# A change to a kernel

A Trainium2 kernel in raw Bass. Each change is traced through the code before it is run; then its result is given, and at the end why.

## The inputs

From the reference program:

~~~python
kernel_name = 'mk_seq_preln_d1_jaxref_r2_728c2d'
_drawn_inputs = setup_inputs
def setup_inputs(seed: int=0):
    np.random.seed(seed)
    _w = jnp.asarray
    def _L0_attn_setup():
        import jax, jax.numpy as jnp
        import numpy as np
        FP32_EPS = 1.1920929e-07
        def rms_norm(x):
            return x * jax.lax.rsqrt(jnp.mean(x * x, axis=-1, keepdims=True) + FP32_EPS)
        key = jax.random.key(seed)
        k1, k2, k3, k4 = jax.random.split(key, 4)
        n_embd, n_qkv = (512, 512)
        B, T = (4, 4096)
        def casted_init(k, out_f, in_f):
            s = 3.0 ** 0.5 * in_f ** (-0.5)
            return jax.random.uniform(k, (out_f, in_f), jnp.float32, -s, s)
        return {'x': jax.random.normal(k1, (B, T, n_embd), jnp.float32), 'w_qkv': casted_init(k2, 3 * n_qkv, n_embd), 'w_swiglu': casted_init(k3, 2 * n_embd, n_qkv), 'w_out': casted_init(k4, n_embd, n_embd)}
    _L0_attn_in = _L0_attn_setup()
    def _L0_ffn_setup():
        import jax, jax.numpy as jnp
        import numpy as np
        E = 8
        K = 2
        B, S, H = (4, 1024, 512)
        key = jax.random.key(seed)
        k1, k2, k3 = jax.random.split(key, 3)
        hidden_states = jax.random.normal(k1, (B, S, H), dtype=jnp.float32)
        weight = jax.random.normal(k2, (E, H, H), dtype=jnp.float32) * 0.02
        bias = jnp.zeros((E, H), dtype=jnp.float32)
        router_weight = jax.random.normal(k3, (E, H), dtype=jnp.float32) * 0.01
        router_bias = jnp.zeros((E,), dtype=jnp.float32)
        return {'hidden_states': hidden_states, 'weight': weight, 'bias': bias, 'router_weight': router_weight, 'router_bias': router_bias}
    _L0_ffn_in = _L0_ffn_setup()
    _d = {'L0_attn_x': _L0_attn_in['x'], 'L0_attn_w_qkv': _L0_attn_in['w_qkv'], 'L0_attn_w_swiglu': _L0_attn_in['w_swiglu'], 'L0_attn_w_out': _L0_attn_in['w_out'], 'L0_ffn_weight': _L0_ffn_in['weight'], 'L0_ffn_bias': _L0_ffn_in['bias'], 'L0_ffn_router_weight': _L0_ffn_in['router_weight'], 'L0_ffn_router_bias': _L0_ffn_in['router_bias']}
    _x0 = _d['L0_attn_x']
    _d['L0_attn_x'] = jax.random.normal(jax.random.fold_in(jax.random.key(seed), 1), (8, 1024, 512), dtype=_x0.dtype)
    del _x0
    return _d
def setup_inputs(seed=0):
    import zlib
    import numpy as np
    out = dict(_drawn_inputs(seed))
    spreads = {'L0_ffn_bias': (0.0, 0.1), 'L0_ffn_router_bias': (0.0, 0.1)}
    factors = {'L0_attn_w_qkv': 2.906}
    for name, (base, spread) in spreads.items():
        noise = np.random.default_rng([zlib.crc32(name.encode()), seed]).standard_normal(out[name].shape)
        drawn = base * np.exp(spread * noise) if base else spread * noise
        out[name] = jnp.asarray(drawn.astype(out[name].dtype))
    for name, factor in factors.items():
        out[name] = (out[name] * factor).astype(out[name].dtype)
    return out
~~~

## The kernel

This version passes the check below. Parts that the changes do not touch are left out, as marked.

~~~python
import numpy as np
import concourse.bass as bass
from concourse import mybir
from contextlib import ExitStack
T = 64
H = 512
E = 8
GROUPS = [29, 23, 12]
LN_EPS = 1e-05
RMS_EPS = 1.1920929e-07
Q1 = 1.0 + RMS_EPS
Q0 = LN_EPS * RMS_EPS
MAGIC = 12582912.0
HALF = 0.5 - 1.0 / 256.0
def build_program(nc, x, wq, wk, wv, wu, wg, wo, wm, bm, wr, br, consts, out):
    f32, f32r = mybir.dt.float32, mybir.dt.float32r
    bf16, u32, i32 = mybir.dt.bfloat16, mybir.dt.uint32, mybir.dt.int32
    ALU = mybir.AluOpType
    ACT = mybir.ActivationFunctionType
    AX = mybir.AxisListType
    NG = len(GROUPS)
    G0 = [sum(GROUPS[:g]) for g in range(NG)]
    NTS = [2 * n + E - 1 for n in GROUPS]
    J0 = [sum(NTS[:g]) for g in range(NG)]
    NJ = sum(NTS)
# ... lines 26 to 29 left out
    wmv = wm.rearrange("e (k p) n -> e p k n", p=128)
    slots = [wk, wv, wq, wg, wu, wo]
    x1d = nc.dram_tensor("x1_scratch", [T * 128, H], f32).ap()
    x1v = x1d.rearrange("(t p) h -> t p h", p=128)
    x2d = [nc.dram_tensor(f"x2_scratch{g}", [GROUPS[g] * 128, H], f32).ap() for g in range(NG)]
    ysd = [nc.dram_tensor(f"y_scratch{g}", [NTS[g] * 128, H], f32).ap() for g in range(NG)]
    ixd = [nc.dram_tensor(f"index_scratch{g}", [NTS[g] * 128, 1], i32).ap() for g in range(NG)]
    ctx = ExitStack()
    with ctx:
        def sb(name, shape, dt=f32):
            return ctx.enter_context(nc.sbuf_tensor(name, shape, dt))
        def sem(name):
            return ctx.enter_context(nc.semaphore(name))
        R = sb("R", [128, E * 4096], f32r)
        F = sb("F", [128, 6 * 512], f32r)
        B = sb("B", [128, 29 * 512])
# ... lines 46 to 48 left out
        X = [blk(0), blk(1), blk(2)]
        XS, WT, KVT, EQT, DD = blk(3), blk(4), blk(5), blk(6), blk(7)
        CW, CKV, TH_, S1 = blk(8), blk(9), blk(10), blk(11)
        XX = [blk(12 + n) for n in range(4)]
        X1 = [blk(16), blk(17)]
        X2 = [blk(18), blk(19)]
        X2T = blk(20)
        ST = [blk(21, 4), blk(25, 4)]
        BB = blk(0, 8)
        XG = [blk(8 + n) for n in range(4)]
        YO = [blk(21 + n) for n in range(3)]
        CX = [blk(24 + n) for n in range(3)]
        CA = [blk(12 + n) for n in range(3)]
        CB = [blk(15 + n) for n in range(3)]
        def fr(n):
            return F[:, n * 512:(n + 1) * 512], Ff[:, n * 512:(n + 1) * 512]
        def w3(slot, part, k, lo=0, n=512):
            at = slot * 4096 + part * 2048 + k * 512 + lo
            return R[:, at:at + n]
        junk = sb("junk", [128, 512], bf16)
        ident = sb("ident", [128, 128])
        ones = sb("ones", [128, 128])
        wrs = sb("wrs", [128, 4, E])
        brs = sb("brs", [128, E])
        revf = sb("revf", [128, E])
        seg = sb("seg", [128, E, max(GROUPS)], bf16)
        zt = sb("zt", [128, max(NTS)], i32)
        tok = sb("tok", [128, max(GROUPS)], i32)
        trib = sb("trib", [128, 128], bf16)
        oneb = sb("oneb", [128, 128], bf16)
        eoff = sb("eoff", [128, max(NTS)])
        mh = sb("mh", [128, 2])
        NSR = 8
# ... lines 82 to 96 left out
        L = sb("L", [128, E, T])
        pos = sb("pos", [128, 2, T], u32)
        pot = sb("pot", [128, 2, T], u32)
        idx = sb("idx", [128, NJ], u32)
        etw = sb("etw", [128, NJ], i32)
        etb = sb("etb", [128, NJ], i32)
        names = ["pK", "pV", "pQ", "pG", "pU", "pO", "pX", "pH"]
        pK, pV, pQ, pG, pU, pO, pX, pH = [
            ctx.enter_context(nc.psum_tensor(n, [128, 512], f32)) for n in names]
        done = {}
# ... lines 107 to 110 left out
        def add(q, label, i, waits, fn):
            count[q] += 1
            done[label, i] = (esem[q], count[q])
            plans[q].append((waits, fn, esem[q], 1))
        dsem = {}
        def dma(q, label, i, ring, waits, fn, n=1):
            key = (label, i % ring)
            s, c = dsem.get(key, (None, 0))
            if s is None:
                s = sem(f"d_{label}_{i % ring}")
            c += 16 * n
            dsem[key] = (s, c)
            done[label, i] = (s, c)
            plans[q].append((waits, fn, s, 16))
        def play(q, e):
            for waits, fn, s, step in plans[q]:
# ... lines 127 to 134 left out
                for ins in (r if isinstance(r, list) else [r]):
                    ins.then_inc(s, step)
        chainsem = sem("s_chain")
        chain = [0]
        def link(e, ins):
            chain[0] += 1
            ins.then_inc(chainsem, 1)
            e.wait_ge(chainsem, chain[0])
        v, a, p, pe = nc.vector, nc.scalar, nc.gpsimd, nc.tensor
        cons = [(ident[:, :], consts["ident"]), (trib[:, :], consts["tri"]), (oneb[:, :], consts["oneb"]),
                (revf[:, :], consts["rev"]), (seg[:, :, :], consts["seg"]), (tok[:, :], consts["tok"]),
                (eoff[:, :], consts["jrow"]),
                (wrs[:, :, :], wr.rearrange("(k p) e -> p k e", p=128)),
                (brs[:, :], br.rearrange("(a e) -> a e", a=1).broadcast_to([128, E]))]
        def load_x(i):
            dma("S", "x", i, 3, [("xs", i - 3), ("xx", i - 3), ("stat", i - 3)],
                lambda e: e.dma_start(X[i % 3], xd[i]))
        def load_w(c, src):
            dma("S", "w", c, 2, [("whi", c - 2), ("wlo", c - 2)],
                lambda e: e.dma_start(ST[c % 2].rearrange("p (k n) -> p k n", k=4), src))
        def split_w(c, slot, waits):
            add("A", "whi", c, [("w", c)] + waits,
                lambda e: a.activation(R[:, slot * 4096:slot * 4096 + 2048], ST[c % 2], ACT.Copy))
            add("V", "wlo", c, [("w", c), ("whi", c)] + waits,
                lambda e: v.tensor_tensor(R[:, slot * 4096 + 2048:slot * 4096 + 4096], ST[c % 2],
                                          Rf[:, slot * 4096:slot * 4096 + 2048], ALU.subtract))
# ... lines 161 to 178 left out
        def stat(i):
            r = i % NSR
            def f(e):
                link(e, v.bn_stats(bst[:, :], X[i % 3]))
                link(e, v.bn_aggr(mv[:, r, :], bst[:, :]))
                v.tensor_scalar(nm[:, r:r + 1], mv[:, r, 0:1], -1.0, None, ALU.mult)
                v.tensor_scalar(pa[:, r, 0:1], mv[:, r, 1:2], LN_EPS, None, ALU.add)
                return v.tensor_scalar(pa[:, r, 1:2], mv[:, r, 1:2], Q1, Q0, ALU.mult, ALU.add)
            add("V", "stat", i, [("x", i), ("xs", i - NSR), ("xx", i - NSR)], f)
        def pool_x(i):
            r = i % NSR
            add("P", "pr", i, [("stat", i), ("mh", 0)],
# ... lines 191 to 195 left out
            add("P", "xx", i, [("r1", i), ("x1", i - 4)],
                lambda e: p.tensor_scalar(XX[i % 4], X[i % 3], nm[:, r:r + 1], r1[:, r:r + 1], ALU.add, ALU.mult))
        def transposes(dst, src):
            for k in range(4):
                ins = pe.transpose(dst[:, k * 128:(k + 1) * 128], src[:, k * 128:(k + 1) * 128], ident[:, :])
            return ins
        def pe_x(i):
            add("E", "XT", i, [("const", 0), ("xs", i), ("xl", i - 1), ("lg", i - 5)],
                lambda e: transposes(pX, XS))
        def xh(i):
            add("A", "xh", i, [("XT", i), ("Qm", i - 1)], lambda e: a.activation(fr(0)[0], pX[:, :], ACT.Copy))
        def xl(i):
            add("V", "xl", i, [("xh", i), ("Qm", i - 1)],
                lambda e: v.tensor_tensor(fr(1)[0], pX[:, :], fr(0)[1], ALU.subtract))
        def token_mm(bank, slot, hi, lo):
            for k in range(4):
                th, tl = hi[:, k * 128:(k + 1) * 128], lo[:, k * 128:(k + 1) * 128]
                pe.matmul(bank[:, :], th, w3(slot, 0, k), start=(k == 0), stop=False)
                pe.matmul(bank[:, :], th, w3(slot, 1, k), start=False, stop=False)
                ins = pe.matmul(bank[:, :], tl, w3(slot, 0, k), start=False, stop=(k == 3))
            return ins
        def qkv(i):
            for label, bank, slot, free in (("Km", pK, 0, "scw"), ("Vm", pV, 1, "sckv"), ("Qm", pQ, 2, "den")):
                add("E", label, i, [("xh", i), ("xl", i), (free, i - 1), ("whi", slot), ("wlo", slot)],
                    lambda e, bank=bank, slot=slot: token_mm(bank, slot, fr(0)[0], fr(1)[0]))
        def sq(i, j):
            r = i % NSR
            add("A", f"sq{j}", i, [("Km" if j == 0 else "Qm", i), (f"ra{j}", i - NSR)],
                lambda e: a.activation(junk[:, :], (pK if j == 0 else pQ)[:, :], ACT.Square,
                                       accum_out=ss[:, r, j:j + 1]))
        def rms(i, j):
            r = i % NSR
            add("P", f"ra{j}", i, [(f"sq{j}", i)],
                lambda e: p.tensor_scalar(sa[:, r, j:j + 1], ss[:, r, j:j + 1], 1.0 / H, RMS_EPS, ALU.mult, ALU.add))
            add("P", f"rr{j}", i, [(f"ra{j}", i), ("expk", i - NSR), ("mh", 0)],
                lambda e: p.tensor_tensor(sr[:, r, j:j + 1], sa[:, r, j:j + 1], mh[:, 0:1], ALU.pow))
            if j:
                add("P", "nq", i, [("rr1", i), ("expq", i - NSR)],
                    lambda e: p.tensor_scalar(nq[:, r:r + 1], sr[:, r, 1:2], -1.0, None, ALU.mult))
        def expk(i):
            r = i % NSR
            add("A", "expk", i, [("rr0", i), ("TW", i - 1), ("kv", i - 1)],
                lambda e: a.activation(WT, pK[:, :], ACT.Exp, scale=sr[:, r, 0:1]))
        def expq(i):
            r = i % NSR
            add("A", "expq", i, [("nq", i), ("TQ", i - 1)],
                lambda e: a.activation(EQT, pQ[:, :], ACT.Exp, scale=nq[:, r:r + 1]))
        def kv(i):
            add("V", "kv", i, [("expk", i), ("Vm", i), ("TKV", i - 1)],
                lambda e: v.tensor_tensor(KVT, WT, pV[:, :], ALU.mult))
        def tr(i):
            add("E", "TW", i, [("expk", i)], lambda e: transposes(pK, WT))
            add("E", "TKV", i, [("kv", i)], lambda e: transposes(pV, KVT))
            add("E", "TQ", i, [("expq", i)], lambda e: transposes(pQ, EQT))
        def scan(i):
            for label, t_, bank, buf, init, war in (("scw", "TW", pK, CW, 1e-06, "den"), ("sckv", "TKV", pV, CKV, 0.0, "y")):
                def f(e, bank=bank, buf=buf, init=init):
                    for k in range(4):
                        first = init if i % 8 == 0 else buf[:, k * 128 + 127:k * 128 + 128]
                        ins = v.tensor_tensor_scan(buf[:, k * 128:(k + 1) * 128], ones[:, :],
                                                   bank[:, k * 128:(k + 1) * 128], first, ALU.mult, ALU.add)
                    return ins
                add("V", label, i, [(t_, i), ("ones", 0), (label, i - 1), (war, i - 1)], f)
        def y_chain(i):
            add("V", "den", i, [("TQ", i), ("scw", i), ("yl", i - 1), ("yh", i - 1)],
                lambda e: v.scalar_tensor_tensor(out=DD, in0=pQ[:, :], scalar=1.0, in1=CW, op0=ALU.add, op1=ALU.mult))
            add("V", "rec", i, [("den", i)], lambda e: v.reciprocal(DD, DD))
            add("V", "y", i, [("rec", i), ("sckv", i)], lambda e: v.tensor_tensor(DD, DD, CKV, ALU.mult))
        def yh(i):
            add("A", "yh", i, [("y", i), ("Um", i - 1)], lambda e: a.activation(fr(2)[0], DD, ACT.Copy))
        def yl(i):
            add("P", "yl", i, [("y", i), ("yh", i), ("Um", i - 1)],
                lambda e: p.tensor_tensor(fr(3)[0], DD, fr(2)[1], ALU.subtract))
        def sw(i):
            add("E", "Gm", i, [("yh", i), ("yl", i), ("s1", i - 1), ("th", i - 1), ("whi", 3), ("wlo", 3)],
                lambda e: token_mm(pG, 3, fr(2)[0], fr(3)[0]))
            add("E", "Um", i, [("h", i - 1), ("whi", 4), ("wlo", 4)],
                lambda e: token_mm(pU, 4, fr(2)[0], fr(3)[0]))
        def th(i):
            add("A", "th", i, [("Gm", i), ("s1", i - 1)], lambda e: a.activation(TH_, pG[:, :], ACT.Tanh, scale=0.5))
        def hc(i):
            add("V", "s1", i, [("th", i), ("HT", i - 1)],
                lambda e: v.scalar_tensor_tensor(out=S1, in0=TH_, scalar=1.0, in1=pG[:, :], op0=ALU.add, op1=ALU.mult))
            add("V", "h", i, [("s1", i), ("Um", i)],
                lambda e: v.scalar_tensor_tensor(out=S1, in0=S1, scalar=0.5, in1=pU[:, :], op0=ALU.mult, op1=ALU.mult))
        def pe_h(i):
            add("E", "HT", i, [("h", i), ("hl", i - 1), ("x2t", i - 2)], lambda e: transposes(pH, S1))
        def hh(i):
            add("A", "hh", i, [("HT", i), ("Om", i - 1)], lambda e: a.activation(fr(4)[0], pH[:, :], ACT.Copy))
        def hl(i):
            add("V", "hl", i, [("hh", i), ("Om", i - 1)],
                lambda e: v.tensor_tensor(fr(5)[0], pH[:, :], fr(4)[1], ALU.subtract))
        def om(i):
            add("E", "Om", i, [("hh", i), ("hl", i), ("x1", i - 1), ("whi", 5), ("wlo", 5)],
                lambda e: token_mm(pO, 5, fr(4)[0], fr(5)[0]))
# ... lines 291 to 295 left out
            def f(e):
                link(e, v.bn_stats(bst2[:, :], X1[i % 2]))
                link(e, v.bn_aggr(mv2[:, r, :], bst2[:, :]))
                v.tensor_scalar(nm2[:, r:r + 1], mv2[:, r, 0:1], -1.0, None, ALU.mult)
                return v.tensor_scalar(a2[:, r:r + 1], mv2[:, r, 1:2], LN_EPS, None, ALU.add)
            add("V", "ln", i, [("x1", i), ("x2n", i - NSR)], f)
        def x2n(i):
# ... lines 303 to 305 left out
            add("P", "x2n", i, [("pr2", i), ("x2st", i - 2), ("XR", i - 2)],
                lambda e: p.tensor_scalar(X2[i % 2], X1[i % 2], nm2[:, r:r + 1], pr2[:, r:r + 1], ALU.add, ALU.mult))
        def store(i):
            dma("S", "x1st", i, 2, [("x1", i)], lambda e: e.dma_start(x1v[i], X1[i % 2]))
            g = group_of[i]
            at = (i - G0[g]) * 128
            dma("S", "x2st", i, 2, [("x2n", i)], lambda e: e.dma_start(x2d[g][at:at + 128, :], X2[i % 2]))
        def pe_r(i):
            add("E", "XR", i, [("x2n", i), ("hl", min(i + 1, T - 1)), ("x2t", i - 1)], lambda e: transposes(pH, X2[i % 2]))
        def x2t(i):
            add("A", "x2t", i, [("XR", i), ("LG", i - 1)], lambda e: a.activation(X2T, pH[:, :], ACT.Copy))
        def pe_lg(i):
            def f(e):
                for k in range(4):
                    ins = pe.matmul(pX[:, 0:E], X2T[:, k * 128:(k + 1) * 128], wrs[:, k, :], start=(k == 0), stop=(k == 3))
                return ins
            add("E", "LG", i, [("x2t", i), ("xl", min(i + 4, T - 1)), ("const", 1), ("lg", i - 1)], f)
        def lg(i):
            add("V", "lg", i, [("LG", i), ("const", 1)],
                lambda e: v.tensor_tensor(L[:, :, i], pX[:, 0:E], brs[:, :], ALU.add))
        def route(g):
            n, t0, nt, j0 = GROUPS[g], G0[g], NTS[g], J0[g]
            last = t0 + n - 1
            base = 21 if g < NG - 1 else 12
            m = E * n
            def tmp(k, w=m):
                at = (base + k // 2) * 512 + (k % 2) * 256
                return B[:, at:at + w]
            def en(ap):
                return ap.rearrange("p (e t) -> p e t", e=E)
            LL = L[:, :, t0:t0 + n]
# ... lines 337 to 343 left out
            cnt, ntl, end, beg = [small[:, 160 + 8 * k:168 + 8 * k] for k in range(4)]
            ejs = (tmp(11), B[:, (base + 6) * 512:(base + 6) * 512 + nt * E])[1]
            ecol = small[:, 192:200]
            def pick(e, Ls, M):
                link(e, v.tensor_reduce(mx, Ls.rearrange("p e t -> p t e"), AX.X, ALU.max))
                link(e, v.tensor_tensor(en(t1), Ls, mx.unsqueeze(1).broadcast_to([128, E, n]), ALU.is_equal))
                link(e, v.tensor_tensor(en(t1), en(t1), revf[:, :].unsqueeze(2).broadcast_to([128, E, n]), ALU.mult))
                link(e, v.tensor_reduce(k1, en(t1).rearrange("p e t -> p t e"), AX.X, ALU.max))
                link(e, v.tensor_tensor(en(M), revf[:, :].unsqueeze(2).broadcast_to([128, E, n]),
                                        k1.unsqueeze(1).broadcast_to([128, E, n]), ALU.is_equal))
            def f1(e):
                pick(e, LL, M1)
                link(e, v.scalar_tensor_tensor(out=en(L2), in0=en(M1), scalar=-3.0e38, in1=LL, op0=ALU.mult, op1=ALU.add))
                pick(e, en(L2), M2)
                return v.tensor_tensor(Mb, M1, M2, ALU.add)
            waits = [("lg", last), ("wlo", 7), ("whi", 7)]
            if g == NG - 1:
                waits += [("x1", last), ("x1st", last), ("x1st", last - 1), ("x2st", last), ("x2st", last - 1),
                          ("XR", last), ("x2n", last)]
            add("V", "rm", g, waits, f1)
            def f2(e):
                pe.matmul(pX[:, 0:m], trib[:, :], Mb, start=True, stop=True)
                return pe.matmul(pX[:, 256:256 + m], oneb[:, :], Mb, start=True, stop=True)
            add("E", "RM", g, [("rm", g), ("lg", last), ("xl", min(last + 4, T - 1)), ("const", 1)], f2)
            def floor_(e, dst, src, mul, extra):
                link(e, v.tensor_scalar(dst, src, mul, extra, ALU.mult, ALU.add))
                link(e, v.tensor_scalar(dst, dst, MAGIC, MAGIC, ALU.add, ALU.subtract))
            def f3(e):
                link(e, v.tensor_copy(rk, pX[:, 0:m]))
                link(e, v.tensor_copy(tot, pX[:, 256:256 + m]))
                link(e, v.tensor_tensor_scan(inc, tmp(12), tot, 0.0, ALU.mult, ALU.add))
                link(e, v.tensor_tensor(exc, inc, tot, ALU.subtract))
                link(e, v.tensor_tensor(rk, rk, exc, ALU.add))
                link(e, v.tensor_copy(cnt, en(inc)[:, :, n - 1]))
                floor_(e, ntl, cnt, 1.0 / 128, 127.0 / 128 - HALF)
                link(e, v.tensor_tensor_scan(end, ones[:, 0:E], ntl, 0.0, ALU.mult, ALU.add))
                link(e, v.tensor_tensor(beg, end, ntl, ALU.subtract))
                link(e, v.tensor_scalar(beg, beg, 128.0, None, ALU.mult))
                link(e, v.tensor_tensor(en(hi), en(rk), beg.unsqueeze(2).broadcast_to([128, E, n]), ALU.add))
                for s, M in ((0, M1), (1, M2)):
                    link(e, v.tensor_tensor(t1, M, hi, ALU.mult))
                    link(e, v.tensor_reduce(ps, en(t1).rearrange("p e t -> p t e"), AX.X, ALU.add))
                    link(e, v.tensor_copy(pos[:, s, t0:t0 + n], ps))
                    floor_(e, hs, ps, 1.0 / 128, -HALF)
                    link(e, v.tensor_scalar(hs, hs, float(1 - 128 * nt), None, ALU.mult))
                    link(e, v.scalar_tensor_tensor(out=ls, in0=ps, scalar=float(nt), in1=hs, op0=ALU.mult, op1=ALU.add))
                    link(e, v.tensor_copy(pot[:, s, t0:t0 + n], ls))
                ej = ejs.rearrange("p (j e) -> p j e", e=E)
                link(e, v.tensor_tensor(ej, eoff[:, 0:nt].unsqueeze(2).broadcast_to([128, nt, E]),
                                        end.unsqueeze(1).broadcast_to([128, nt, E]), ALU.is_ge))
                col = tmp(9)[:, 0:nt]
                link(e, v.tensor_reduce(col, ej, AX.X, ALU.add))
                link(e, v.tensor_scalar(col, col, float(E - 1), None, ALU.min))
                link(e, v.tensor_scalar(etb[:, j0:j0 + nt], col, 512.0, None, ALU.mult))
                return v.tensor_scalar(etw[:, j0:j0 + nt], col, 4096.0, None, ALU.mult)
            def fseg(e):
                return v.tensor_copy(en(tmp(12)), seg[:, :, 0:n])
            add("V", "seg", g, [("rm", g), ("const", 1)], fseg)
            add("V", "pos", g, [("RM", g), ("seg", g)], f3)
            def scat(t, s):
                return lambda e: p.indirect_dma_start(
                    ixd[g], bass.IndirectOffsetOnAxis(ap=pot[:, s, t0 + t:t0 + t + 1], axis=0), tok[:, t:t + 1], None)
            for t in range(n):
                for s in (0, 1):
                    scatters.append((g, lambda c=t * 2 + s, fn=scat(t, s): dma(
                        "P", f"scat{g}", c, 1, [("pos", g), ("ix0", g), ("const", 1)], fn)))
            scatters.append((g, lambda: dma("S", "ixl", g, 1, [(f"scat{g}", 2 * n - 1)], lambda e: e.dma_start(
                idx[:, j0:j0 + nt].bitcast(i32), ixd[g].rearrange("(p j) o -> p (j o)", p=128)))))
        scatters = []
        def scatter_some(m):
            for _ in range(min(m, len(scatters))):
                scatters.pop(0)[1]()
# ... lines 416 to 423 left out
        for c in range(1, 6):
            split_w(c, c, [])
        ends = [G0[g] + GROUPS[g] - 1 for g in range(NG)]
        for i in range(T + 5):
            on = lambda k: 0 <= k < T
            if on(i - 2):
                pe_h(i - 2)
            if on(i):
                qkv(i)
            if on(i + 1):
                pe_x(i + 1)
            if on(i - 2):
                om(i - 2)
            if on(i - 3):
                pe_r(i - 3)
            if on(i - 1):
                sw(i - 1)
            if on(i - 3):
                pe_lg(i - 3)
            if on(i):
                tr(i)
            if on(i - 2):
                hh(i - 2)
            if on(i):
                sq(i, 0)
                expk(i)
            if on(i - 1):
                yh(i - 1)
            if on(i):
                sq(i, 1)
                expq(i)
            if on(i + 1):
                xh(i + 1)
            if on(i - 3):
                x2t(i - 3)
            if on(i - 1):
                th(i - 1)
            if on(i - 1):
                scan(i - 1)
                y_chain(i - 1)
            if on(i - 2):
                hl(i - 2)
            if on(i + 2):
                stat(i + 2)
            if on(i):
                kv(i)
            if on(i + 1):
                xl(i + 1)
            if on(i - 2):
                x1(i - 2)
            if on(i - 1):
                hc(i - 1)
            if on(i - 3):
                lg(i - 3)
            if on(i):
                rms(i, 0)
            if on(i - 1):
                yl(i - 1)
            if on(i):
                rms(i, 1)
            if on(i + 2):
                pool_x(i + 2)
            if on(i - 2):
                x2n(i - 2)
            if on(i + 3):
                load_x(i + 3)
            if on(i - 2):
                store(i - 2)
            if i == 2:
                split_w(6, 6, [])
                split_w(7, 7, [])
            if i < T:
                scatter_some(6)
            if i - 3 in ends:
                route(ends.index(i - 3))
        need = {0: ("Km", T - 1), 1: ("Vm", T - 1), 2: ("Qm", T - 1), 3: ("Gm", T - 1), 4: ("Um", T - 1), 5: ("Om", T - 1)}
        nc_last = []
        for n, slot in enumerate(range(6)):
            c = 8 + n
            dma("S", "w", c, 2, [("whi", c - 2), ("wlo", c - 2)] + [("pos", g) for g in range(NG - 1)],
                lambda e, c=c, slot=slot: e.dma_start(ST[c % 2].rearrange("p (k n) -> p k n", k=4), wmv[slot]))
            split_w(c, slot, [need[slot]])
        dma("S", "bb", 0, 1, [("xx", T - 1), ("stat", T - 1), ("TQ", T - 1), ("y", T - 1), ("yh", T - 1), ("yl", T - 1),
                              ("XT", T - 1), ("kv", T - 1)],
            lambda e: e.dma_start(BB.rearrange("p (e n) -> p e n", e=E),
                                  bm.rearrange("(a e) n -> a e n", a=1).broadcast_to([128, E, H])))
        TA = [pX, pH]
        YB = [pK, pV]
        def gather(J):
            g = tile_group[J]
            w = [("ixl", g), ("GT", J - 4)]
            if J < 4:
                w += [("x2st", ends[g] - 1), ("x2st", ends[g]), ("y", T - 1), ("HT", T - 1), ("h", T - 1), ("yl", T - 1)]
            if J in J0:
                w += [("x2st", ends[g] - 1), ("x2st", ends[g])]
            dma("P", "g", J, 4, w, lambda e: p.indirect_dma_start(
                XG[J % 4], None, x2d[g], bass.IndirectOffsetOnAxis(ap=idx[:, J:J + 1], axis=0)))
        def gt(J):
            w = [("g", J), ("gl", J - 2)]
            if J < 2:
                w += [("pos", NG - 1), ("x2t", T - 1), ("lg", T - 1)]
            add("E", "GT", J, w, lambda e: transposes(TA[J % 2], XG[J % 4]))
        def gh(J):
            w = [("GT", J), ("MM", J - 2)]
            if J < 2:
                w += [("Om", T - 1), ("Um", T - 1), ("Qm", T - 1)]
            add("A", "gh", J, w, lambda e: a.activation(fr(2 * (J % 2))[0], TA[J % 2][:, :], ACT.Copy))
        def gl(J):
            add("V", "gl", J, [("gh", J), ("MM", J - 2)],
                lambda e: v.tensor_tensor(fr(2 * (J % 2) + 1)[0], TA[J % 2][:, :], fr(2 * (J % 2))[1], ALU.subtract))
# ... lines 534 to 537 left out
            def f(e):
                r = e.value_load(etw[0:1, J:J + 1], min_val=0, max_val=(E - 1) * 4096)
                hi, lo = fr(2 * (J % 2))[0], fr(2 * (J % 2) + 1)[0]
                bank = YB[J % 2]
                for k in range(4):
                    wh = R[:, bass.ds(r + k * 512, 512)]
                    pe.matmul(bank[:, :], hi[:, k * 128:(k + 1) * 128], wh, start=(k == 0), stop=False)
                    pe.matmul(bank[:, :], lo[:, k * 128:(k + 1) * 128], wh, start=False, stop=False)
                    wl = R[:, bass.ds(r + (2048 + k * 512), 512)]
                    ins = pe.matmul(bank[:, :], hi[:, k * 128:(k + 1) * 128], wl, start=False, stop=(k == 3))
                return ins
# ... lines 549 to 553 left out
            def f(e):
                r = e.value_load(etb[0:1, J:J + 1], min_val=0, max_val=(E - 1) * 512)
                return v.tensor_tensor(YO[J % 3], YB[J % 2][:, :], BB[:, bass.ds(r, 512)], ALU.add)
            add("V", "ya", J, w, f)
        def yst(J):
            g = tile_group[J]
            at = (J - J0[g]) * 128
            dma("S", "yst", J, 3, [("ya", J)], lambda e: e.dma_start(ysd[g][at:at + 128, :], YO[J % 3]))
# ... lines 562 to 570 left out
        def comb(t):
            add("V", "c1", t, [("cx", t), ("ca", t)], lambda e: v.tensor_tensor(CX[t % 3], CX[t % 3], CA[t % 3], ALU.add))
            add("V", "c2", t, [("c1", t), ("cb", t)], lambda e: v.tensor_tensor(CX[t % 3], CX[t % 3], CB[t % 3], ALU.add))
        def ost(t):
            dma("S", "ost", t, 3, [("c2", t)], lambda e: e.dma_start(od[t], CX[t % 3]))
        behind = {J: [] for J in range(NJ)}
        for g in range(NG - 1):
            first, width = J0[g + 1] + 4, NTS[g + 1] - 5
            for n in range(GROUPS[g]):
                behind[first + n * width // GROUPS[g]].append(G0[g] + n)
        for J in range(4):
            gather(J)
        gt(0)
        gh(0)
        gl(0)
        pending = []
        for J in range(NJ):
            if J + 1 < NJ:
                gt(J + 1)
                gh(J + 1)
                gl(J + 1)
            mm(J)
            for t in pending:
                comb(t)
                ost(t)
            pending = []
            ya(J)
            yst(J)
            if J + 4 < NJ:
                gather(J + 4)
            if J >= 8:
                scatter_some(1)
            for t in behind[J]:
                comb_load(t)
                pending.append(t)
        for t in pending:
            comb(t)
            ost(t)
        tail = list(range(G0[NG - 1], T))
# ... lines 610 to 636 left out
def kernel(**inputs):
# ... lines 638 to 641 left out
    def give(name, a):
        a = np.ascontiguousarray(a)
        arrays[name] = a
        aps[name] = nc.dram_tensor(name, a.shape, mybir.dt.from_np(a.dtype), kind="ExternalInput").ap()
# ... lines 646 to 649 left out
    gm, ntm = max(GROUPS), 2 * max(GROUPS) + E - 1
    ar = np.arange(128)
    seg = np.ones((128, E, gm), np.float32)
    seg[:, :, 0] = 0
    consts = {
# ... lines 655 to 657 left out
        "rev": give("c_rev", np.tile(np.arange(E, 0, -1, dtype=np.float32), (128, 1))),
        "seg": give("c_seg", seg.astype(bf)),
        "tok": give("c_tok", (ar[:, None] + 128 * np.arange(gm)[None, :]).astype(np.int32)),
        "jrow": give("c_jrow", np.tile(np.arange(ntm, dtype=np.float32), (128, 1))),
# ... lines 662 to 669 left out
    br = give("in_br", inputs["L0_ffn_router_bias"])
    out = nc.dram_tensor("out_0_dram", (8, 1024, H), mybir.dt.float32, kind="ExternalOutput").ap()
# ... lines 672 to 675 left out
~~~

## The check

Each version is built for the chip and then run in the instruction-level simulator with its race detector on. The run must end, and the outputs must be finite and agree with the reference within bounds. A version can fail by a data race, a semaphore race, a deadlock, NaN or inf, wrong values, a read of memory that it has not written, or a refusal by the build. The simulator fills memory that was never written with NaN and refuses most reads of bytes that still belong to an earlier tile.

## Change 1, to the kernel above

~~~diff
--- before.py
+++ after.py
@@ -69,7 +69,8 @@
         ident = sb("ident", [128, 128])
         ones = sb("ones", [128, 128])
         wrs = sb("wrs", [128, 4, E])
-        brs = sb("brs", [128, E])
+        brc = sb("brc", [E, 1])
+        LT = sb("LT", [E, 128])
         revf = sb("revf", [128, E])
         seg = sb("seg", [128, E, max(GROUPS)], bf16)
         zt = sb("zt", [128, max(NTS)], i32)
@@ -145,7 +146,7 @@
                 (revf[:, :], consts["rev"]), (seg[:, :, :], consts["seg"]), (tok[:, :], consts["tok"]),
                 (eoff[:, :], consts["jrow"]),
                 (wrs[:, :, :], wr.rearrange("(k p) e -> p k e", p=128)),
-                (brs[:, :], br.rearrange("(a e) -> a e", a=1).broadcast_to([128, E]))]
+                (brc[:, :], br.rearrange("(e a) -> e a", a=1))]
         def load_x(i):
             dma("S", "x", i, 3, [("xs", i - 3), ("xx", i - 3), ("stat", i - 3)],
                 lambda e: e.dma_start(X[i % 3], xd[i]))
@@ -199,8 +200,9 @@
             for k in range(4):
                 ins = pe.transpose(dst[:, k * 128:(k + 1) * 128], src[:, k * 128:(k + 1) * 128], ident[:, :])
             return ins
+        held = []
         def pe_x(i):
-            add("E", "XT", i, [("const", 0), ("xs", i), ("xl", i - 1), ("lg", i - 5)],
+            add("E", "XT", i, [("const", 0), ("xs", i), ("xl", i - 1), ("lg", i - 6), ("lt", i - 5)] + held,
                 lambda e: transposes(pX, XS))
         def xh(i):
             add("A", "xh", i, [("XT", i), ("Qm", i - 1)], lambda e: a.activation(fr(0)[0], pX[:, :], ACT.Copy))
@@ -266,9 +268,10 @@
         def yl(i):
             add("P", "yl", i, [("y", i), ("yh", i), ("Um", i - 1)],
                 lambda e: p.tensor_tensor(fr(3)[0], DD, fr(2)[1], ALU.subtract))
-        def sw(i):
+        def gm(i):
             add("E", "Gm", i, [("yh", i), ("yl", i), ("s1", i - 1), ("th", i - 1), ("whi", 3), ("wlo", 3)],
                 lambda e: token_mm(pG, 3, fr(2)[0], fr(3)[0]))
+        def um(i):
             add("E", "Um", i, [("h", i - 1), ("whi", 4), ("wlo", 4)],
                 lambda e: token_mm(pU, 4, fr(2)[0], fr(3)[0]))
         def th(i):
@@ -317,12 +320,23 @@
         def pe_lg(i):
             def f(e):
                 for k in range(4):
-                    ins = pe.matmul(pX[:, 0:E], X2T[:, k * 128:(k + 1) * 128], wrs[:, k, :], start=(k == 0), stop=(k == 3))
+                    ins = pe.matmul(pX[0:E, 0:128], wrs[:, k, :], X2T[:, k * 128:(k + 1) * 128], start=(k == 0), stop=(k == 3))
                 return ins
             add("E", "LG", i, [("x2t", i), ("xl", min(i + 4, T - 1)), ("const", 1), ("lg", i - 1)], f)
+        def lt(i):
+            add("A", "lt", i, [("LG", i), ("const", 1), ("LTT", i - 1)],
+                lambda e: a.activation(LT[:, :], pX[0:E, 0:128], ACT.Identity, bias=brc[:, 0:1]))
+        def pe_lt(i):
+            add("E", "LTT", i, [("lt", i), ("xl", min(i + 5, T - 1))],
+                lambda e: pe.transpose(pX[:, 256:256 + E], LT[:, :], ident[0:E, 0:E]))
         def lg(i):
-            add("V", "lg", i, [("LG", i), ("const", 1)],
-                lambda e: v.tensor_tensor(L[:, :, i], pX[:, 0:E], brs[:, :], ALU.add))
+            add("V", "lg", i, [("LTT", i)], lambda e: v.tensor_copy(L[:, :, i], pX[:, 256:256 + E]))
+        side, cursor = [], [0, -1]
+        def pop(m=1):
+            for _ in range(m):
+                if not side or side[0].__name__ == "rank_mm":
+                    return
+                side.pop(0)()
         def route(g):
             n, t0, nt, j0 = GROUPS[g], G0[g], NTS[g], J0[g]
             last = t0 + n - 1
@@ -344,71 +358,83 @@
             cnt, ntl, end, beg = [small[:, 160 + 8 * k:168 + 8 * k] for k in range(4)]
             ejs = (tmp(11), B[:, (base + 6) * 512:(base + 6) * 512 + nt * E])[1]
             ecol = small[:, 192:200]
-            def pick(e, Ls, M):
-                link(e, v.tensor_reduce(mx, Ls.rearrange("p e t -> p t e"), AX.X, ALU.max))
-                link(e, v.tensor_tensor(en(t1), Ls, mx.unsqueeze(1).broadcast_to([128, E, n]), ALU.is_equal))
-                link(e, v.tensor_tensor(en(t1), en(t1), revf[:, :].unsqueeze(2).broadcast_to([128, E, n]), ALU.mult))
-                link(e, v.tensor_reduce(k1, en(t1).rearrange("p e t -> p t e"), AX.X, ALU.max))
-                link(e, v.tensor_tensor(en(M), revf[:, :].unsqueeze(2).broadcast_to([128, E, n]),
-                                        k1.unsqueeze(1).broadcast_to([128, E, n]), ALU.is_equal))
-            def f1(e):
-                pick(e, LL, M1)
-                link(e, v.scalar_tensor_tensor(out=en(L2), in0=en(M1), scalar=-3.0e38, in1=LL, op0=ALU.mult, op1=ALU.add))
-                pick(e, en(L2), M2)
-                return v.tensor_tensor(Mb, M1, M2, ALU.add)
-            waits = [("lg", last), ("wlo", 7), ("whi", 7)]
+            waits = [("lg", last), ("wlo", 7), ("whi", 7), ("const", 1)]
             if g == NG - 1:
                 waits += [("x1", last), ("x1st", last), ("x1st", last - 1), ("x2st", last), ("x2st", last - 1),
                           ("XR", last), ("x2n", last)]
-            add("V", "rm", g, waits, f1)
-            def f2(e):
-                pe.matmul(pX[:, 0:m], trib[:, :], Mb, start=True, stop=True)
-                return pe.matmul(pX[:, 256:256 + m], oneb[:, :], Mb, start=True, stop=True)
-            add("E", "RM", g, [("rm", g), ("lg", last), ("xl", min(last + 4, T - 1)), ("const", 1)], f2)
-            def floor_(e, dst, src, mul, extra):
-                link(e, v.tensor_scalar(dst, src, mul, extra, ALU.mult, ALU.add))
-                link(e, v.tensor_scalar(dst, dst, MAGIC, MAGIC, ALU.add, ALU.subtract))
-            def f3(e):
-                link(e, v.tensor_copy(rk, pX[:, 0:m]))
-                link(e, v.tensor_copy(tot, pX[:, 256:256 + m]))
-                link(e, v.tensor_tensor_scan(inc, tmp(12), tot, 0.0, ALU.mult, ALU.add))
-                link(e, v.tensor_tensor(exc, inc, tot, ALU.subtract))
-                link(e, v.tensor_tensor(rk, rk, exc, ALU.add))
-                link(e, v.tensor_copy(cnt, en(inc)[:, :, n - 1]))
-                floor_(e, ntl, cnt, 1.0 / 128, 127.0 / 128 - HALF)
-                link(e, v.tensor_tensor_scan(end, ones[:, 0:E], ntl, 0.0, ALU.mult, ALU.add))
-                link(e, v.tensor_tensor(beg, end, ntl, ALU.subtract))
-                link(e, v.tensor_scalar(beg, beg, 128.0, None, ALU.mult))
-                link(e, v.tensor_tensor(en(hi), en(rk), beg.unsqueeze(2).broadcast_to([128, E, n]), ALU.add))
-                for s, M in ((0, M1), (1, M2)):
-                    link(e, v.tensor_tensor(t1, M, hi, ALU.mult))
-                    link(e, v.tensor_reduce(ps, en(t1).rearrange("p e t -> p t e"), AX.X, ALU.add))
-                    link(e, v.tensor_copy(pos[:, s, t0:t0 + n], ps))
-                    floor_(e, hs, ps, 1.0 / 128, -HALF)
-                    link(e, v.tensor_scalar(hs, hs, float(1 - 128 * nt), None, ALU.mult))
-                    link(e, v.scalar_tensor_tensor(out=ls, in0=ps, scalar=float(nt), in1=hs, op0=ALU.mult, op1=ALU.add))
-                    link(e, v.tensor_copy(pot[:, s, t0:t0 + n], ls))
-                ej = ejs.rearrange("p (j e) -> p j e", e=E)
-                link(e, v.tensor_tensor(ej, eoff[:, 0:nt].unsqueeze(2).broadcast_to([128, nt, E]),
-                                        end.unsqueeze(1).broadcast_to([128, nt, E]), ALU.is_ge))
-                col = tmp(9)[:, 0:nt]
-                link(e, v.tensor_reduce(col, ej, AX.X, ALU.add))
-                link(e, v.tensor_scalar(col, col, float(E - 1), None, ALU.min))
-                link(e, v.tensor_scalar(etb[:, j0:j0 + nt], col, 512.0, None, ALU.mult))
-                return v.tensor_scalar(etw[:, j0:j0 + nt], col, 4096.0, None, ALU.mult)
-            def fseg(e):
-                return v.tensor_copy(en(tmp(12)), seg[:, :, 0:n])
-            add("V", "seg", g, [("rm", g), ("const", 1)], fseg)
-            add("V", "pos", g, [("RM", g), ("seg", g)], f3)
+            steps = [0]
+            def go(fn, extra=(), label=None):
+                n_ = steps[0]
+                steps[0] += 1
+                w = ([(f"rt{g}", n_ - 1)] if n_ else waits) + list(extra)
+                def put():
+                    add("V", f"rt{g}", n_, w, fn)
+                    if label:
+                        done[label, g] = done[f"rt{g}", n_]
+                side.append(put)
+            revb = revf[:, :].unsqueeze(2).broadcast_to([128, E, n])
+            def pick(Ls, M):
+                go(lambda e: v.tensor_reduce(mx, Ls.rearrange("p e t -> p t e"), AX.X, ALU.max))
+                go(lambda e: v.tensor_tensor(en(t1), Ls, mx.unsqueeze(1).broadcast_to([128, E, n]), ALU.is_equal))
+                go(lambda e: v.tensor_tensor(en(t1), en(t1), revb, ALU.mult))
+                go(lambda e: v.tensor_reduce(k1, en(t1).rearrange("p e t -> p t e"), AX.X, ALU.max))
+                go(lambda e: v.tensor_tensor(en(M), revb, k1.unsqueeze(1).broadcast_to([128, E, n]), ALU.is_equal))
+            def floor_(dst, src, mul, extra):
+                go(lambda e: v.tensor_scalar(dst, src, mul, extra, ALU.mult, ALU.add))
+                go(lambda e: v.tensor_scalar(dst, dst, MAGIC, MAGIC, ALU.add, ALU.subtract))
+            pick(LL, M1)
+            go(lambda e: v.scalar_tensor_tensor(out=en(L2), in0=en(M1), scalar=-3.0e38, in1=LL, op0=ALU.mult, op1=ALU.add))
+            pick(en(L2), M2)
+            go(lambda e: v.tensor_tensor(Mb, M1, M2, ALU.add), label="rm")
+            def rank_mm():
+                def f(e):
+                    pe.matmul(pX[:, 0:m], trib[:, :], Mb, start=True, stop=True)
+                    return pe.matmul(pX[:, 256:256 + m], oneb[:, :], Mb, start=True, stop=True)
+                add("E", "RM", g, [("rm", g), ("lg", min(cursor[0] - 4, T - 1)), ("lt", min(cursor[0] - 3, T - 1)), ("xl", min(cursor[0] + 1, T - 1))], f)
+                if g < NG - 1:
+                    held.append(("rk", g))
+            side.append(rank_mm)
+            go(lambda e: v.tensor_copy(en(tmp(12)), seg[:, :, 0:n]))
+            go(lambda e: v.tensor_copy(rk, pX[:, 0:m]), [("RM", g)])
+            go(lambda e: v.tensor_copy(tot, pX[:, 256:256 + m]), label="rk")
+            go(lambda e: v.tensor_tensor_scan(inc, tmp(12), tot, 0.0, ALU.mult, ALU.add))
+            go(lambda e: v.tensor_tensor(exc, inc, tot, ALU.subtract))
+            go(lambda e: v.tensor_tensor(rk, rk, exc, ALU.add))
+            go(lambda e: v.tensor_copy(cnt, en(inc)[:, :, n - 1]))
+            floor_(ntl, cnt, 1.0 / 128, 127.0 / 128 - HALF)
+            go(lambda e: v.tensor_tensor_scan(end, ones[:, 0:E], ntl, 0.0, ALU.mult, ALU.add))
+            go(lambda e: v.tensor_tensor(beg, end, ntl, ALU.subtract))
+            go(lambda e: v.tensor_scalar(beg, beg, 128.0, None, ALU.mult))
+            go(lambda e: v.tensor_tensor(en(hi), en(rk), beg.unsqueeze(2).broadcast_to([128, E, n]), ALU.add))
+            for s_, M in ((0, M1), (1, M2)):
+                go(lambda e, M=M: v.tensor_tensor(t1, M, hi, ALU.mult))
+                go(lambda e: v.tensor_reduce(ps, en(t1).rearrange("p e t -> p t e"), AX.X, ALU.add))
+                go(lambda e, s_=s_: v.tensor_copy(pos[:, s_, t0:t0 + n], ps))
+                floor_(hs, ps, 1.0 / 128, -HALF)
+                go(lambda e: v.tensor_scalar(hs, hs, float(1 - 128 * nt), None, ALU.mult))
+                go(lambda e: v.scalar_tensor_tensor(out=ls, in0=ps, scalar=float(nt), in1=hs, op0=ALU.mult, op1=ALU.add))
+                go(lambda e, s_=s_: v.tensor_copy(pot[:, s_, t0:t0 + n], ls))
+            ej = ejs.rearrange("p (j e) -> p j e", e=E)
+            col = tmp(9)[:, 0:nt]
+            go(lambda e: v.tensor_tensor(ej, eoff[:, 0:nt].unsqueeze(2).broadcast_to([128, nt, E]),
+                                         end.unsqueeze(1).broadcast_to([128, nt, E]), ALU.is_ge))
+            go(lambda e: v.tensor_reduce(col, ej, AX.X, ALU.add))
+            go(lambda e: v.tensor_scalar(col, col, float(E - 1), None, ALU.min))
+            go(lambda e: v.tensor_scalar(etb[:, j0:j0 + nt], col, 512.0, None, ALU.mult))
+            go(lambda e: v.tensor_scalar(etw[:, j0:j0 + nt], col, 4096.0, None, ALU.mult), label="pos")
             def scat(t, s):
                 return lambda e: p.indirect_dma_start(
                     ixd[g], bass.IndirectOffsetOnAxis(ap=pot[:, s, t0 + t:t0 + t + 1], axis=0), tok[:, t:t + 1], None)
-            for t in range(n):
-                for s in (0, 1):
-                    scatters.append((g, lambda c=t * 2 + s, fn=scat(t, s): dma(
-                        "P", f"scat{g}", c, 1, [("pos", g), ("ix0", g), ("const", 1)], fn)))
-            scatters.append((g, lambda: dma("S", "ixl", g, 1, [(f"scat{g}", 2 * n - 1)], lambda e: e.dma_start(
-                idx[:, j0:j0 + nt].bitcast(i32), ixd[g].rearrange("(p j) o -> p (j o)", p=128)))))
+            def start_scatters():
+                for t in range(n):
+                    for s in (0, 1):
+                        scatters.append((g, lambda c=t * 2 + s, fn=scat(t, s): dma(
+                            "P", f"scat{g}", c, 1, [("pos", g), ("ix0", g), ("const", 1)], fn)))
+                scatters.append((g, load_index))
+            side.append(start_scatters)
+            def load_index():
+                dma("S", "ixl", g, 1, [(f"scat{g}", 2 * n - 1)], lambda e: e.dma_start(
+                idx[:, j0:j0 + nt].bitcast(i32), ixd[g].rearrange("(p j) o -> p (j o)", p=128)))
         scatters = []
         def scatter_some(m):
             for _ in range(min(m, len(scatters))):
@@ -424,96 +450,90 @@
         for c in range(1, 6):
             split_w(c, c, [])
         ends = [G0[g] + GROUPS[g] - 1 for g in range(NG)]
+        freed = {0: ("Km", T - 1), 1: ("Vm", T - 1), 2: ("Qm", T - 1), 3: ("Gm", T - 1), 4: ("Um", T - 1), 5: ("Om", T - 1)}
+        def load_e(slot):
+            c = 8 + slot
+            dma("S", "w", c, 2, [("whi", c - 2), ("wlo", c - 2)] + [("pos", g) for g in range(NG - 1)],
+                lambda e: e.dma_start(ST[c % 2].rearrange("p (k n) -> p k n", k=4), wmv[slot]))
         for i in range(T + 5):
-            on = lambda k: 0 <= k < T
-            if on(i - 2):
-                pe_h(i - 2)
-            if on(i):
-                qkv(i)
-            if on(i + 1):
-                pe_x(i + 1)
-            if on(i - 2):
-                om(i - 2)
-            if on(i - 3):
-                pe_r(i - 3)
-            if on(i - 1):
-                sw(i - 1)
-            if on(i - 3):
-                pe_lg(i - 3)
-            if on(i):
-                tr(i)
-            if on(i - 2):
-                hh(i - 2)
-            if on(i):
-                sq(i, 0)
-                expk(i)
-            if on(i - 1):
-                yh(i - 1)
-            if on(i):
-                sq(i, 1)
-                expq(i)
-            if on(i + 1):
-                xh(i + 1)
-            if on(i - 3):
-                x2t(i - 3)
-            if on(i - 1):
-                th(i - 1)
-            if on(i - 1):
-                scan(i - 1)
-                y_chain(i - 1)
-            if on(i - 2):
-                hl(i - 2)
-            if on(i + 2):
-                stat(i + 2)
-            if on(i):
-                kv(i)
-            if on(i + 1):
-                xl(i + 1)
-            if on(i - 2):
-                x1(i - 2)
-            if on(i - 1):
-                hc(i - 1)
-            if on(i - 3):
-                lg(i - 3)
-            if on(i):
-                rms(i, 0)
-            if on(i - 1):
-                yl(i - 1)
-            if on(i):
-                rms(i, 1)
-            if on(i + 2):
-                pool_x(i + 2)
-            if on(i - 2):
-                x2n(i - 2)
-            if on(i + 3):
-                load_x(i + 3)
-            if on(i - 2):
-                store(i - 2)
+            cursor[0] = i
+            def at(fn, j, *more):
+                if 0 <= j < T:
+                    fn(j, *more)
+                    return True
+            def vec(fn, j):
+                if at(fn, j) and cursor[1] < i:
+                    pop()
+            at(pe_h, i - 2)
+            at(qkv, i)
+            at(pe_x, i + 1)
+            at(om, i - 2)
+            at(pe_r, i - 3)
+            at(gm, i - 1)
+            at(pe_lt, i - 4)
+            at(um, i - 1)
+            at(pe_lg, i - 3)
+            at(tr, i)
+            if side and side[0].__name__ == "rank_mm":
+                side.pop(0)()
+                cursor[1] = i
+            at(hh, i - 2)
+            at(sq, i, 0)
+            at(expk, i)
+            at(yh, i - 1)
+            at(sq, i, 1)
+            at(expq, i)
+            at(xh, i + 1)
+            at(x2t, i - 3)
+            at(th, i - 1)
+            at(lt, i - 3)
+            vec(scan, i - 1)
+            vec(y_chain, i - 1)
+            vec(hl, i - 2)
+            vec(stat, i + 2)
+            vec(kv, i)
+            vec(xl, i + 1)
+            vec(x1, i - 2)
+            vec(lg, i - 4)
+            if i >= T:
+                n = i - T
+                for slot in ((0, 1, 2), (3, 4), (5,))[n] if n < 3 else ():
+                    split_w(8 + slot, slot, [freed[slot]])
+            vec(hc, i - 1)
+            at(rms, i, 0)
+            at(yl, i - 1)
+            at(rms, i, 1)
+            at(pool_x, i + 2)
+            at(x2n, i - 2)
+            at(load_x, i + 3)
+            if i == T - 1:
+                load_e(0)
+                load_e(1)
+            if i == T:
+                load_e(2)
+                load_e(3)
+                load_e(4)
+            if i == T + 1:
+                load_e(5)
+            at(store, i - 2)
             if i == 2:
                 split_w(6, 6, [])
                 split_w(7, 7, [])
             if i < T:
                 scatter_some(6)
-            if i - 3 in ends:
-                route(ends.index(i - 3))
-        need = {0: ("Km", T - 1), 1: ("Vm", T - 1), 2: ("Qm", T - 1), 3: ("Gm", T - 1), 4: ("Um", T - 1), 5: ("Om", T - 1)}
-        nc_last = []
-        for n, slot in enumerate(range(6)):
-            c = 8 + n
-            dma("S", "w", c, 2, [("whi", c - 2), ("wlo", c - 2)] + [("pos", g) for g in range(NG - 1)],
-                lambda e, c=c, slot=slot: e.dma_start(ST[c % 2].rearrange("p (k n) -> p k n", k=4), wmv[slot]))
-            split_w(c, slot, [need[slot]])
+            if i - 4 in ends:
+                route(ends.index(i - 4))
         dma("S", "bb", 0, 1, [("xx", T - 1), ("stat", T - 1), ("TQ", T - 1), ("y", T - 1), ("yh", T - 1), ("yl", T - 1),
                               ("XT", T - 1), ("kv", T - 1)],
             lambda e: e.dma_start(BB.rearrange("p (e n) -> p e n", e=E),
                                   bm.rearrange("(a e) n -> a e n", a=1).broadcast_to([128, E, H])))
-        TA = [pX, pH]
+        TA = [pG, pU]
         YB = [pK, pV]
         def gather(J):
             g = tile_group[J]
             w = [("ixl", g), ("GT", J - 4)]
             if J < 4:
-                w += [("x2st", ends[g] - 1), ("x2st", ends[g]), ("y", T - 1), ("HT", T - 1), ("h", T - 1), ("yl", T - 1)]
+                w += [("y", T - 1), ("HT", T - 1), ("h", T - 1), ("yl", T - 1)]
             if J in J0:
                 w += [("x2st", ends[g] - 1), ("x2st", ends[g])]
             dma("P", "g", J, 4, w, lambda e: p.indirect_dma_start(
@@ -521,7 +541,7 @@
         def gt(J):
             w = [("g", J), ("gl", J - 2)]
             if J < 2:
-                w += [("pos", NG - 1), ("x2t", T - 1), ("lg", T - 1)]
+                w += [("h", T - 1), ("th", T - 1)]
             add("E", "GT", J, w, lambda e: transposes(TA[J % 2], XG[J % 4]))
         def gh(J):
             w = [("GT", J), ("MM", J - 2)]
@@ -575,7 +595,7 @@
             dma("S", "ost", t, 3, [("c2", t)], lambda e: e.dma_start(od[t], CX[t % 3]))
         behind = {J: [] for J in range(NJ)}
         for g in range(NG - 1):
-            first, width = J0[g + 1] + 4, NTS[g + 1] - 5
+            first, width = J0[g + 1] + 3, NTS[g + 1] - 4
             for n in range(GROUPS[g]):
                 behind[first + n * width // GROUPS[g]].append(G0[g] + n)
         for J in range(4):
@@ -583,27 +603,29 @@
         gt(0)
         gh(0)
         gl(0)
-        pending = []
+        waiting = []
         for J in range(NJ):
             if J + 1 < NJ:
                 gt(J + 1)
                 gh(J + 1)
                 gl(J + 1)
             mm(J)
-            for t in pending:
+            if side and side[0].__name__ == "rank_mm":
+                side.pop(0)()
+            pop(2)
+            for t in [t for at_, t in waiting if at_ + 2 <= J]:
                 comb(t)
                 ost(t)
-            pending = []
+            waiting = [(at_, t) for at_, t in waiting if at_ + 2 > J]
             ya(J)
             yst(J)
             if J + 4 < NJ:
                 gather(J + 4)
-            if J >= 8:
-                scatter_some(1)
+            scatter_some(1)
             for t in behind[J]:
                 comb_load(t)
-                pending.append(t)
-        for t in pending:
+                waiting.append((J, t))
+        for _, t in waiting:
             comb(t)
             ost(t)
         tail = list(range(G0[NG - 1], T))
~~~

### Trace

1. Hunks in order.
 - `brs` goes; `brc` [8,1] and `LT` [8,128] arrive, and the bias DMA follows.
 - `pe_x` waits `lg i-6`, `lt i-5` and `held`.
 - `sw` is split into `gm` and `um`.
 - The router matmul is swapped into `pX[0:8,0:128]`; `lt` (A), `LTT` (E, into `pX[:,256:264]`) and a copying `lg` follow.
 - `route` becomes a `side` list of single V steps, `rank_mm` and `start_scatters`.
 - The main loop pops that list; `load_e` and `split_w` move into it; `route` is called at `i-4`.
 - `TA` becomes `pG, pU`; the waits of `gather` and `gt` change.
 - `behind` shifts by one, and the J loop pops two steps per trip, one scatter per trip, and combines two trips late.

2. Space. R is 131072 bytes a partition, F 12288, B 59392, together 202752. The printed small tensors come to 3860 (junk to mh, old `brs` included) and 4860 (L to etb), giving 211472. Lines 82 to 96 are left out; from their uses, the fifteen statistics tensors need about 688, so 212160, or about 212320 if every tensor is padded to 32 bytes. The change removes 32 bytes and adds 512 plus 4 (or 32), giving about 212650 to 212830 against about 208 KiB. It fits on this estimate, though narrowly, and `small` is assumed to be carved from B because its definition is not printed.

3. Operands. The swapped matmul contracts 128 partitions: `wrs[:, k, :]` [128,8] stationary, `X2T` slice [128,128] moving, out [8,128]. All are fp32 and the result lies in one bank. `lt` adds `brc[:, 0:1]` per partition, which is expert e on partition e, matching the output rows. The Trainium skill's ScalarE page gives `func(scale*in + bias)` with a per-partition bias. `LTT` turns [8,128] into [128,8] with `ident[0:8,0:8]`; it writes 8 fp32 columns. `lg` copies them into `L[:, :, i]`. `brc` is filled by the constants DMA, awaited by `lt` as `("const", 1)`; no reader of `brs` remains in the printed lines.

4. Bank pX at a middle trip, i=35. E order: XT(36), LTT(31), LG(32), then TW/TKV/TQ(35).
 - XT(36) waits xl(35), lg(30) and lt(31), so the copy of LTT(30) and the read of LG(31) are over.
 - LTT(31) waits lt(31) and xl(36); xl waits xh, so both readers of XT(36) are done.
 - LG(32) waits lg(31), which read LTT(31), and xl(36).
 - XT(37) on the next trip waits lt(32) and lg(31).
Could LG collide with the V read of columns 256:264, since bank and quadrant are shared? `("lg", i - 1)` on LG excludes it. Could its `start` clear an open sum? LG is the only accumulating group there and its four matmuls are consecutive. `LT` is guarded by `("LTT", i - 1)`.

5. Does LTT(31) waiting xl(36) of the same trip form a cycle? V before xl(36) has scan(34), y_chain(34), hl(33), stat(37), kv(35). These need TW/TKV/TQ(34), hh(33), expk(35) and Vm(35), all from E work before LTT(31). xh(36) follows expq(35) on A, which needs nq(35), which needs Qm(35), also earlier on E. yl(34) needs y(34) and yh(34), neither needing LTT. LG(32) waiting lg(31) needs V to pass x1(33), which needs Om(33), earlier on E. Um(34) needs h(33), from the previous trip. No cycle.

6. First and last trips. The first LTT(0) is at i=4, waiting lt(0) from i=3 and xl(5) from i=4. From i=63 on there is no XT; LTT waits xl(63). lg(63) is at i=67, inside `range(T + 5)` = 0..68, and route(2) follows at its end.

7. Side list, group 0. route at i=32. Steps to `rm`: 5+1+5+1 = 12. Nine `vec` calls give 9 at i=33 and 3 at i=34; the front is then `rank_mm`. At i=35 it is issued after `tr`, with `cursor[1] = 35` stopping pops. RM waits rm, lg(31), lt(32), xl(36): exactly the last readers of LTT(31), LG(32) and XT(36). `held` then gives XT(37) a wait on `rk`, the second of the two PSUM copies.
 At i=36 V runs scan(35), seg, y_chain(35), rk copy, hl(34), tot copy. Does V need XT(37) first? hl(34) needs HT(34), issued before XT(37); y_chain needs TQ(35), from i=35. So `rk` is reachable.
 Every `go` waits its predecessor `rt{g}, n_-1`, replacing `link`; loop values are bound by `M=M` and `s_=s_`, and `pick` and `floor_` bind by argument. Steps keep the old order, so the shared temporaries keep their lifetimes.

8. Remaining steps after `rm`: 13 + 16 + 5 = 34. Group 0 finishes at i=39 and scatters 59 entries by i=48. Group 1: route at i=55, RM at 58, then 27 steps through 61. At i=62 stat(64) is absent, leaving 8 pops: 7 steps and `start_scatters`. pos(1) is therefore on V before load_e(0) at i=63 waits for it. Twelve of its 47 scatter entries go out at i=62 and 63; the other 35 use J=0..34. gather(65) is issued at J=61, after its index load.

9. Group 2: at i=68 no `vec` stage is in range, so all steps run in the J loop. Twelve steps use J=0..5. At J=6 `rank_mm` goes to E after MM(6), and the copies follow on V; ya(6) needs MM(6), which precedes RM. The 34 steps end at J=22. Scatters 35..59 end before gather(118) at J=114. RM owns pX because `TA = [pG, pU]`. Is pG free? `("h", T - 1), ("th", T - 1)` cover th, s1 and h, all readers of both banks.
 Its temporaries begin at block 12 and overlap CA and CB. The first comb load is at J=68; partly left out are its waits, but it reads y tiles whose ya on V follows step J=22.

10. Weights. S at i=63: loads 8, 9; at i=64: loads 10, 11, 12, then store(62). Load 12 waits whi(10) and wlo(10), emitted that trip after lt(61) and lg(60). Those need XR(61), then x2n(61), then x2st(59), stored at i=61. Load 13 at i=65 waits whi/wlo(11); x1(63) needs x1st(61), issued at i=63. No store behind a load is needed to release it. Overwrites of slots 0..5 wait Km, Vm, Qm, Gm, Um, Om(63), each already issued on E.

11. gather(1..3) lose their x2st waits, yet gather(0) holds them through `J in J0` and the same Pool queue has waited. `behind` reaches 68+47=115 and 121+25=146, below 149; at most one load a trip, combined before the third successor, suits a ring of 3.

12. The MM, ya and comb_load waits are left out; any wait there on pos(2) at a small J would matter, but no printed line shows one. The riskiest new access is RM overwriting pX in mid-loop; `("lg", min(cursor[0] - 4, T - 1)), ("lt", ...), ("xl", ...)` and `held.append(("rk", g))` close both sides. The narrow space margin is the next risk. Forecast: the version should pass.

Verdict before the run: it passes the check (chance of passing: 76 in 100).

### Result

The version passed the check.

## Why change 1 passed

A near version deadlocked:

~~~text
DeadlockException: Deadlock detected!
simulate(): machine quiescent with 57 timeline(s) still parked — deadlock:
  core 0 I-16553: parked on SemWait { wait: SyncWait { sync_type: semaphore, id: 100, ant_name: Some("s_V"), wait_mode: sem_ge_imm, wait_value: Some(507), wait_reg: None }, receive_overhead_ns: 29 }
  core 0 I-2020: pa
~~~

From that version to this one:

~~~diff
--- before.py
+++ after.py
@@ -332,5 +332,5 @@
         def lg(i):
             add("V", "lg", i, [("LTT", i)], lambda e: v.tensor_copy(L[:, :, i], pX[:, 256:256 + E]))
-        side, cursor = [], [0]
+        side, cursor = [], [0, -1]
         def pop(m=1):
             for _ in range(m):
@@ -463,5 +463,5 @@
                     return True
             def vec(fn, j):
-                if at(fn, j):
+                if at(fn, j) and cursor[1] < i:
                     pop()
             at(pe_h, i - 2)
@@ -477,4 +477,5 @@
             if side and side[0].__name__ == "rank_mm":
                 side.pop(0)()
+                cursor[1] = i
             at(hh, i - 2)
             at(sq, i, 0)
~~~

The change could most easily have broken at the group-ranking matmul. `rank_mm` is issued on TensorE after `at(tr, i)` and waits `("xl", min(cursor[0] + 1, T - 1))`. For group 0 that is trip 35 and xl(36), which VectorE receives later in the same trip, at `vec(xl, i + 1)`.

Without the guard, the side list keeps moving in trip 35. The pop after scan(34) puts the `seg` copy on VectorE. The pop after y_chain(34) puts `v.tensor_copy(rk, pX[:, 0:m])` there, waiting `("RM", g)`. RM waits xl(36), which sits behind that copy on the same in-order queue, so neither can move.

`cursor[1] = i` with `and cursor[1] < i` stops the pops for that trip. The `rk` copy then enters in trip 36, behind xl(36). Group 1 repeats this in trip 58 with xl(59).

The deadlock message shows an instruction parked on `s_V` at 507. It does not name the pair; likely this is RM or another wait on VectorE work stuck behind the copy. The three differing hunks are exactly this guard. The deciding rule comes from the code: a queue plays its plan in order, so a wait must not depend on a later entry of its own queue.

On a chip. No chip run of this version is shown, and a pass in the simulator leaves that open.

The trace in hindsight. The forecast was right, but only partly for the deciding reason. Step 7 recorded "`cursor[1] = 35` stopping pops" and placed the `rk` copy in trip 36, which is correct. It tested only XT(37) against that copy, and did not say that RM's wait on xl(36) would close a cycle within trip 35. Step 5 tested the same kind of cycle for LTT, LG and Um but not for RM, and step 12 ranked the overwrite of `pX` as riskiest.

The recounts agree: 12 steps, then 34, RM in trips 35 and 58, 35 scatters left over, and J=22 for the last step.

Steps 2, 9, 10, 11 and 12 leaned on left-out lines or estimates. The pass settles the space estimate and the MM, ya and comb_load waits for this check.

To carry over. When one block of work is cut into steps interleaved with other stages on an in-order queue, check for each step's cross-engine wait whether the awaited instruction itself waits on something issued later on that same queue, in the very trip where it is issued.
